# A change to a kernel

A Trainium2 kernel in raw Bass. Each change is traced through the code before it is run; then its result is given, and at the end why.

## The inputs

From the reference program:

~~~python
kernel_name = 'mk_flamingo_gated_d4_seqx_r8_de5c3e'
~~~

The reference program's inputs, by name, type and shape:

~~~text
x: float32 [32, 64, 256]
ctx_2048: float32 [32, 64, 256]
mask_BxSxS2_ff0: float32 [32, 64, 64]
g_xattn: float32 [4]
g_ffn: float32 [4]
L0_xattn_w: float32 [256]
L0_xattn_u: float32 [256]
L0_ffn_Wg: float32 [704, 256]
L0_ffn_Wu: float32 [704, 256]
L0_ffn_Wd: float32 [256, 704]
L0_ffn_Wr: float32 [8, 256]
L0_ffn_Ag: float32 [8, 16, 256]
L0_ffn_Bg: float32 [8, 704, 16]
L0_ffn_Au: float32 [8, 16, 256]
L0_ffn_Bu: float32 [8, 704, 16]
L0_ffn_Ad: float32 [8, 16, 704]
L0_ffn_Bd: float32 [8, 256, 16]
L1_ffn_w_gate_up: float32 [2048, 256]
L1_ffn_w_proj: float32 [256, 1024]
L2_xattn_wq: float32 [256, 256]
L2_xattn_bq: float32 [256]
L2_xattn_wk: float32 [256, 256]
L2_xattn_bk: float32 [256]
L2_xattn_wv: float32 [256, 256]
L2_xattn_bv: float32 [256]
L2_xattn_wo: float32 [256, 256]
L2_xattn_bo: float32 [256]
L2_ffn_gate_w: float32 [1024, 256]
L2_ffn_gate_b: float32 [1024]
L2_ffn_val_w: float32 [1024, 256]
L2_ffn_val_b: float32 [1024]
L2_ffn_out_w: float32 [256, 1024]
L2_ffn_out_b: float32 [256]
L3_xattn_Wq: float32 [64, 64]
L3_xattn_bq: float32 [64]
L3_xattn_Wk: float32 [64, 64]
L3_xattn_bk: float32 [64]
L3_xattn_Wv: float32 [64, 64]
L3_xattn_bv: float32 [64]
L3_xattn_Wo: float32 [64, 64]
L3_xattn_bo: float32 [64]
L3_ffn_W1: float32 [1024, 256]
L3_ffn_W2: float32 [256, 1024]
L3_ffn_W3: float32 [1024, 256]
~~~

## The kernel

This version passes the check below. Parts that the changes do not touch are left out, as marked.

~~~python
import concourse.bass as bass
from concourse import mybir
from contextlib import ExitStack
F32 = mybir.dt.float32
BF16 = mybir.dt.bfloat16
F16 = mybir.dt.float16
I32 = mybir.dt.int32
ACT = mybir.ActivationFunctionType
ALU = mybir.AluOpType
AX = mybir.AxisListType.X
P = 128
BATCH, SEQ, DIM = 32, 64, 256
TOK = BATCH * SEQ
TILES = TOK // P
BT = 4
BLOCKS = TILES // BT
BTOK = BT * P
BB = BTOK // SEQ
KC = DIM // P
# ... lines 20 to 25 left out
FF1 = FF2 = FF3 = 1024
# ... lines 27 to 30 left out
PHASE = {n: i for i, n in enumerate(("wkv", "moe", "conv", "ternary", "attn2", "bit", "attn3", "had"))}
class Chain:
    def __init__(self, eng, sem):
        self.eng, self.sem, self.n, self.loop = eng, sem, 0, None
# ... lines 35 to 37 left out
    def hold(self, but=0):
# ... lines 39 to 44 left out
        self.loop, self.before = (i, links), self.n
# ... lines 46 to 49 left out
def flamingo_kernel(nc, a, out):
    ctx = ExitStack()
    with ctx:
        def sb(name, shape, dt=F32):
            return ctx.enter_context(nc.sbuf_tensor("sb_" + name, shape, dt))
        def sem(name):
            return ctx.enter_context(nc.semaphore(name))
        banks = ctx.enter_context(nc.psum_tensor("banks", [P, 8, 512], F32))
        bank = [banks[:, i, :] for i in range(8)]
# ... lines 59 to 71 left out
        work = sb("work", [P, 13 * 1024])
        shelf = sb("shelf", [P, 7456])
        raw = sb("raw", [P, 6144])
        def part(base, at, shape, dt=F32):
            size = 1
            for s in shape[1:]:
                size *= s
            words = size if dt == F32 else (size + 1) // 2
            v = base[0:shape[0], at:at + words]
            if dt != F32:
                v = v.bitcast(dt)
            names = "abcdef"[:len(shape) - 1]
            if len(names) > 1:
                v = v.rearrange(f"p ({' '.join(names)}) -> p {' '.join(names)}",
                                **{n: s for n, s in zip(names[1:], shape[2:])})
            return v, at + words
# ... lines 88 to 127 left out
        def merge(i):
            mean, m2 = [st[:, :, 1], st[:, :, 4]], [st[:, :, 2], st[:, :, 5]]
            if i == 0:
                nc.vector.tensor_tensor(mv[:, :, 0], mean[0], mean[1], ALU.add)
                nc.vector.tensor_tensor(mv[:, :, 1], mean[0], mean[1], ALU.subtract)
# ... lines 133 to 144 left out
        def norm_step(link, i, but=0):
# ... lines 146 to 150 left out
        def apply_statistics(b):
            for t in range(BT):
                ins = nc.vector.tensor_scalar(xn[:, t, :], x[:, BT * b + t, :],
                                              mv[:, t, 0:1], rs[:, t:t + 1], ALU.subtract, ALU.mult)
            ins.then_inc(xn_ready, 1)
        def normalise(link, b, step=None):
            if step in (None, 0):
                statistics(link, b)
            if step in (None, 1):
                rsqrt(link, ve[:, :], rs[:, :], nt[:, :], rs[:, :].bitcast(I32))
            if step in (None, 2):
                apply_statistics(b)
# ... lines 163 to 169 left out
        w_time, at = part(work, 0, [P, KC, BTOK])
        kT, at = part(work, at, [P, KC, BTOK])
        vT, at = part(work, at, [P, KC, BTOK])
        o_sh, at = part(work, at, [P, KC, BTOK + 1])
        p_sh, at = part(work, at, [P, KC, BTOK + 1])
        q_sh, at = part(work, at, [P, KC, BTOK + 1])
        gap, at = part(work, at, [P, KC, BTOK])
        a_old, at = part(work, at, [P, KC, BTOK])
        e_old, at = part(work, at, [P, KC, BTOK])
        a_new, at = part(work, at, [P, KC, BTOK])
        e_new, at = part(work, at, [P, KC, BTOK])
        ev_old, at = part(work, at, [P, KC, BTOK])
# ... lines 182 to 268 left out
        def wkv_vector(dve, link, ph):
            dve.wait_ge(x_rest_in, 16)
            def gaps(b, steps):
# ... lines 272 to 283 left out
                nc.vector.tensor_tensor(gap, o_sh[:, :, 0:BTOK], kT, ALU.subtract).then_inc(gap_ready, 1)
                if steps:
                    norm_step(link, 10)
            def block_(b, last):
                now = 0 if last else 1
# ... lines 289 to 294 left out
                if not last:
                    link.mark(tile_statistics((b + 2) % BLOCKS))
                dve.wait_ge(wkv_exp, 4 * b + 2)
                for c in range(KC):
# ... lines 299 to 302 left out
                    if not last:
# ... lines 304 to 306 left out
                    if not last:
# ... lines 308 to 311 left out
                if not last:
# ... lines 313 to 315 left out
                if not last:
# ... lines 317 to 321 left out
                if not last:
# ... lines 323 to 337 left out
        wgT, at = part(shelf, 0, [P, KC, FF0])
        wuT, at = part(shelf, at, [P, KC, FF0])
        wdT, at = part(shelf, at, [P, len(MC0), DIM])
        agT, at = part(shelf, at, [P, KC, ER])
        auT, at = part(shelf, at, [P, KC, ER])
        adT, at = part(shelf, at, [P, len(MC0), ER])
        bgT, at = part(shelf, at, [P, FF0])
        buT, at = part(shelf, at, [P, FF0])
        bdT, at = part(shelf, at, [P, DIM])
        wrT, at = part(shelf, at, [P, KC, E0])
        assert at <= 7456, at
        moe_xT, at = part(work, 0, [P, KC, BTOK])
        z, at = part(work, at, [P, 2, BTOK])
        zz, at = part(work, at, [P, 4, BTOK])
        mm, at = part(work, at, [P, 4, BTOK])
        sg, at = part(work, at, [P, 2, BTOK])
        hb, at = part(work, at, [P, 3, 2, BTOK])
        dd, at = part(work, at, [P, 2, BTOK])
        pr, at = part(work, at, [P, BT, E0])
        eq, at = part(work, at, [P, BT, E0])
        hot, at = part(work, at, [P, 4, BT, E0])
        hot_wide = hb[:, 1:3, :, :].rearrange("p v j (t r) -> p (v j) t r", t=BT)
        down8, at = part(work, at, [P, E0])
        rt, at = part(work, at, [P, 4, BT])
# ... lines 362 to 382 left out
        PLACE0 = {mv_: k for k, mv_ in enumerate(ORDER0)}
# ... lines 384 to 386 left out
        def moe_weights(sp):
            def two(dst, name):
                sp.dma_start(dst, a[name].rearrange("(c p) n -> p c n", p=P)).then_inc(moe_in, 16)
            full = NM - 1
            for dst, name in ((wgT, "wgT0"), (wuT, "wuT0"), (agT, "agT0"), (auT, "auT0")):
                two(dst, name)
            for dst, name in ((wdT, "wdT0"), (adT, "adT0")):
                sp.dma_start(dst[:, 0:full, :], a[name][0:full * P, :].rearrange("(c p) n -> p c n", p=P)).then_inc(moe_in, 16)
                sp.dma_start(dst[0:FF0 - full * P, full, :], a[name][full * P:FF0, :]).then_inc(moe_in, 16)
            for dst, name in ((bgT, "bg0"), (buT, "bu0"), (bdT, "bd0")):
                sp.dma_start(dst, a[name]).then_inc(moe_in, 16)
            sp.dma_start(wrT, a["wrT0"].rearrange("(c p) n -> p c n", p=P), allow_slow_non_contiguous=True).then_inc(moe_in, 16)
        MOE_DMAS = 12
        def moe_tensor(pe, ph):
            def gate_up(b, m, v):
                m0, ms = MC0[m]
                g, u = bank[2 * (m % 2)][0:ms, :], bank[2 * (m % 2) + 1][up_rows(m), :]
                if v == 0:
                    both = [(dst, w, c) for dst, w in ((g, wgT), (u, wuT)) for c in range(KC)]
                    if ms < P:
                        both = [(dst, w, c) for c in range(KC) for dst, w in ((g, wgT), (u, wuT))]
                    for dst, w, c in both:
                        ins = nc.tensor.matmul(dst, w[:, c, m0:m0 + ms], moe_xT[:, c, :],
                                               start=c == 0, stop=c == KC - 1, skip_group_check=True)
                else:
                    for dst, w, k in ((g, bgT, v - 1), (u, buT, v + 1)):
                        ins = nc.tensor.matmul(dst, w[:, m0:m0 + ms], zz[:, k, :],
# ... lines 414 to 432 left out
            def block_(b, last):
# ... lines 434 to 439 left out
                for k, w in enumerate((agT, auT)):
# ... lines 441 to 469 left out
                if not last:
# ... lines 471 to 483 left out
        def moe_scalar(act, link, ph):
            def silu(b, k):
                m, v = ORDER0[k]
                ms = MC0[m][1]
                act.wait_ge(moe_gu, 18 * b + k + 1)
                if k >= 2:
                    act.wait_ge(moe_h, 18 * b + k - 1)
                nc.scalar.activation(sg[0:ms, m % 2, :], bank[2 * (m % 2)][0:ms, :], ACT.Silu).then_inc(moe_silu, 1)
            with act.Fori(0, BLOCKS) as b:
# ... lines 493 to 502 left out
                silu(b, 0)
                silu(b, 1)
                act.wait_ge(hot_turned, b + 1)
                for k in range(4):
                    nc.scalar.activation(mm[:, k, :], bank[4 + k][:, :], ACT.Copy, scale=2.0).then_inc(mm_ready, 1)
                    if k == 1:
                        silu(b, 2)
                for k in range(3, 18):
                    silu(b, k)
        def moe_vector(dve, link, ph):
            def wide(v):
                return v.unsqueeze(2).broadcast_to([P, BT, E0])
            def gated(b, k):
                m, v = ORDER0[k]
                ms = MC0[m][1]
                dve.wait_ge(moe_silu, 18 * b + k + 1)
                if m >= 2:
                    dve.wait_ge(moe_down, NM * b + m - 1)
                nc.vector.tensor_tensor(hb[0:ms, v, m % 2, :], sg[0:ms, m % 2, :],
                                        bank[2 * (m % 2) + 1][up_rows(m), :], ALU.mult).then_inc(moe_h, 1)
            ternary_clip(dve, link)
            for b in range(BLOCKS):
# ... lines 525 to 530 left out
                nc.vector.tensor_tensor(pr, lg, wide(rt[:, 0, :]), ALU.subtract).then_inc(shifted, 1)
# ... lines 532 to 535 left out
                d8 = down8.unsqueeze(1).broadcast_to([P, BT, E0])
# ... lines 537 to 548 left out
                nc.vector.tensor_copy(
                    hot_wide.rearrange("p k t (e r) -> p (k t) e r", e=E0),
                    hot.rearrange("p k t e -> p (k t) e").unsqueeze(3).broadcast_to([P, 4 * BT, E0, R0])
                ).then_inc(hot_ready, 1)
                gated(b, 0)
                gated(b, 1)
                dve.wait_ge(z_ready, b + 1)
                for choice in range(2):
                    dve.wait_ge(mm_ready, 4 * b + choice + 1)
                    if choice == 1:
                        link(nc.vector.tensor_tensor(mm[:, 1, :], mm[:, 1, :], mm[:, 0, :], ALU.subtract))
# ... lines 560 to 562 left out
                for k in range(2, 18):
                    gated(b, k)
                    if k == 5:
                        dve.wait_ge(moe_turned, b + 1)
                        normalise(link, (b + 1) % BLOCKS)
                    elif k == 11 and b < 3:
                        ternary_levels(link, b)
                    elif k == 17 and b < 3:
# ... lines 571 to 581 left out
        xg, at = part(work, 0, [P, G1, BB * W1])
        xg = xg.rearrange("p g (b s) -> p g b s", b=BB)
        yT, at = part(work, at, [P, 2, BTOK])
        assert at <= 13 * 1024, at
        xn_twice, at = part(work, at, [P, BT, G1, P])
# ... lines 587 to 594 left out
        def conv_tensor(pe, ph):
# ... lines 596 to 603 left out
            def block_(b, last):
# ... lines 605 to 616 left out
                if not last:
# ... lines 618 to 651 left out
        def conv_vector(dve, link, ph):
            link(nc.vector.memset(xg[:, :, :, 0:PAD], 0.0))
            nc.vector.memset(xg[SEQ:P, :, :, W1 - 1:W1], 0.0).then_inc(pad_ready, 1)
            def twice(b):
                dve.wait_ge(xn_ready, BLOCKS * ph + b + 1)
                nc.vector.tensor_copy(
                    xn_twice.rearrange("p t g (w i) -> p (t g) w i", w=2),
                    xn[:, :, :].rearrange("p t (g i) -> p (t g) i", g=G1).unsqueeze(2).broadcast_to([P, BT * G1, 2, SEQ])
# ... lines 660 to 666 left out
            def block_(b, last):
                dve.wait_ge(twice_ready, b + 1)
                normalise(link, (b + 1) % BLOCKS)
                if not last:
# ... lines 671 to 689 left out
        late = sb("late", [P, 8192])
        w_abs, at = part(late, 0, [P, PARTS1], BF16)
        w_mean, at = part(late, at, [P, PARTS1], BF16)
        w_tmp, at = part(late, at, [P, 2 * FF1], BF16)
        w_flag, at = part(late, at, [P, 2 * FF1], BF16)
# ... lines 695 to 733 left out
        def ternary_signs(act):
            for n, dst in enumerate(tern_dsts):
                ins = nc.scalar.activation(dst, raw[:, n * 2 * FF1:(n + 1) * 2 * FF1], ACT.Sign)
# ... lines 737 to 746 left out
        def ternary_quantise(dve, link, n):
            lo, hi = n * 2 * FF1, (n + 1) * 2 * FF1
            w = w_abs[:, lo:hi]
            link(nc.vector.tensor_tensor(w_tmp, w_tmp, w, ALU.subtract))
# ... lines 751 to 757 left out
        x_hi, at = part(work, 0, [P, KC, BTOK], F16)
        x_lo, at = part(work, at, [P, KC, BTOK], F16)
        sg1, at = part(work, at, [P, 2, BTOK])
        h1, at = part(work, at, [P, 4, BTOK])
        h1s, at = part(work, at, [P, 4, BTOK])
        h1q, at = part(work, at, [P, BTOK])
        rms, at = part(work, at, [P, BT])
        inv1, at = part(work, at, [P, BT])
        nt1, at = part(work, at, [P, BT])
# ... lines 767 to 776 left out
        def ternary_tensor(pe, ph):
            pe.wait_ge(tern_ready, 1)
            def gate_up(b, m):
                if m >= 2:
                    pe.wait_ge(t_h, MC * b + m - 1)
                for half in range(2):
                    for c in range(KC):
                        for n, xs in enumerate((x_hi, x_lo)):
# ... lines 785 to 809 left out
            def block_(b, last):
                pe.wait_ge(t_lo, b + 1)
                gate_up(b, 0)
                for m in range(1, MC):
# ... lines 814 to 816 left out
                    if m == MC - 1 and not last:
# ... lines 818 to 839 left out
        def ternary_vector(dve, link, ph):
            def low(b):
                dve.wait_ge(t_hi, b + 1)
                for c in range(KC):
                    ins = nc.vector.tensor_tensor(x_lo[:, c, :], bank[c], x_hi[:, c, :], ALU.subtract)
# ... lines 845 to 852 left out
            def block_(b, last):
                for m in range(MC):
# ... lines 855 to 859 left out
                    if 1 <= m <= 3:
                        normalise(link, (b + 1) % BLOCKS, step=m - 1)
# ... lines 862 to 864 left out
                if not last:
# ... lines 866 to 882 left out
        w1T, at = part(shelf, 3360, [P, KC, FF3])
        w3T, at = part(shelf, at, [P, KC, FF3])
# ... lines 885 to 887 left out
        w2b, _ = part(late, 5632, [P, KC, FF3])
# ... lines 889 to 893 left out
        def had_sync(sp):
            for dst, name in ((w1T, "w1T3"), (w3T, "w3T3")):
                sp.dma_start(dst, a[name].rearrange("(c p) n -> p c n", p=P)).then_inc(had_in, 16)
        def had_first(sp):
            sp.dma_start(w2n, a["w2_3"].rearrange("(c p) n -> p c n", p=P)).then_inc(w2_in, 16)
        def had_butterflies(pool, link, ph):
            pool.wait_ge(w2_in, 16)
            pool.wait_ge(tern_ready, 1)
            for n in range(20):
# ... lines 903 to 908 left out
                src, dst = (w2n, w2b) if n // 2 % 2 == 0 else (w2b, w2n)
                def pairs(v):
                    return v.rearrange("p c (n two h) -> p (c n) two h", two=2, h=1 << n // 2)
                ins = nc.gpsimd.tensor_tensor(pairs(dst)[:, :, n % 2, :], pairs(src)[:, :, 0, :],
                                              pairs(src)[:, :, 1, :], (ALU.add, ALU.subtract)[n % 2])
# ... lines 914 to 917 left out
        xT3, at = part(work, 0, [P, KC, BTOK])
        sg3, at = part(work, at, [P, 2, BTOK])
        h3, at = part(work, at, [P, 4, BTOK])
# ... lines 921 to 927 left out
        def had_tensor(pe, ph):
            def gate_up(b, m):
                if m >= 2:
                    pe.wait_ge(f_h, MC * b + m - 1)
                for half, w in enumerate((w1T, w3T)):
# ... lines 933 to 950 left out
            def block_(b, last):
                pe.wait_ge(f_xT, b + 1)
                gate_up(b, 0)
                for m in range(1, MC):
# ... lines 955 to 958 left out
                    if m == MC - 1 and not last:
# ... lines 960 to 995 left out
        def had_vector(dve, link, ph):
            with dve.Fori(0, BLOCKS) as b:
                link.enter(b, LN_LINKS)
                dve.wait_ge(f_turned, b + 1)
                for m in range(MC):
# ... lines 1001 to 1005 left out
                    if 1 <= m <= 3:
                        normalise(link, (b + 1) % BLOCKS, step=m - 1)
# ... lines 1008 to 1017 left out
        def quantise(link, src, mid, dst, factor, least, qs=qs, top=None, scales=None):
# ... lines 1019 to 1030 left out
            return nc.vector.tensor_scalar(dst, mid, -ROUND, 127.0, ALU.add, ALU.min)
        wqT2, at = part(shelf, 0, [P, KC, DIM], BF16)
        woT2, at = part(shelf, at, [P, KC, DIM], BF16)
        wkT2, at = part(shelf, at, [P, KC, DIM])
        wvT2, at = part(shelf, at, [P, KC, DIM])
        sq_b, at = part(shelf, at, [P, DIM])
        so_b, at = part(shelf, at, [P, DIM])
        bv_b, at = part(shelf, at, [P, DIM])
        bo_b, at = part(shelf, at, [P, DIM])
        bk_c, at = part(shelf, at, [P, KC])
        bq_c, at = part(shelf, at, [P, KC])
        ws, at = part(shelf, at, [P, 2, KC])
        wr, at = part(shelf, at, [P, 2, KC])
        assert at <= 3360, at
        w_nat, _ = part(late, 5632, [P, 2, KC, DIM])
        w_int, _ = part(late, 5632 + 1024, [P, 2, KC, DIM], BF16)
        diag, _ = part(late, 5632 + 1536, [P, 2, KC, P])
        q_mid, at = part(late, 5632, [P, BT, DIM])
        q_int, at = part(late, at, [P, BT, DIM], BF16)
        q_intT, at = part(late, at, [P, KC, BTOK], BF16)
        o_intT, at = part(late, at, [P, KC, BTOK], BF16)
# ... lines 1052 to 1054 left out
        o_mid, at = part(work, 0, [P, BT, DIM])
        o_int, at = part(work, at, [P, BT, DIM], BF16)
        qT2, at = part(work, at, [P, KC, BTOK])
        kT2, at = part(work, at, [P, KC, BTOK])
        ctd, at = part(work, at, [P, KC, BB * 2 * SEQ])
        km, at = part(work, at, [P, 2, 2 * 8 * SEQ])
        vm, at = part(work, at, [P, 2, 2, H2 // 2, VW])
        sc, at = part(work, at, [P, 2, H2, SEQ])
        pt2, at = part(work, at, [P, H2 // 2, P])
        m2, at = part(work, at, [P, 2, H2])
        ctk, at = part(work, at, [P, KC, BTOK])
# ... lines 1066 to 1100 left out
        def attn2_sync(sp, ph):
            sp.wait_ge(x_done, updated(min(ph, 2), 0))
            for dst, n in ((wkT2, "wkT2"), (wvT2, "wvT2")):
                sp.dma_start(dst, a[n].rearrange("(c p) n -> p c n", p=P)).then_inc(a2_in, 16)
            for dst, n in ((bv_b, "bv2"), (bo_b, "bo2")):
                sp.dma_start(dst, a[n].rearrange("(o n) -> o n", o=1).broadcast_to([P, DIM])).then_inc(a2_in, 16)
            for dst, n in ((bk_c, "bk2"), (bq_c, "bq2")):
                sp.dma_start(dst, a[n]).then_inc(a2_in, 16)
            sp.wait_ge(fwht_ready, 1)
            for k, n in enumerate(("wq2", "wo2")):
# ... lines 1111 to 1166 left out
        def attn2_prep_scalar(act):
            act.wait_ge(w2_step, 2)
            for k, (dst, scl) in enumerate(((wqT2, sq_b), (woT2, so_b))):
                nc.scalar.activation(dst.rearrange("p c n -> p (c n)"), bf_bank(k)[:, 0:KC * DIM], ACT.Copy)
                ins = nc.scalar.activation(scl, bank[2 + k][:, 0:DIM], ACT.Copy)
            ins.then_inc(a2_w_ready, 1)
        def attn2_tensor(pe, ph):
# ... lines 1174 to 1250 left out
            def block_(b, last):
# ... lines 1252 to 1255 left out
                for t in range(BT):
                    if t + 1 < BT:
                        scores(b, t + 1)
                    elif not last:
# ... lines 1260 to 1265 left out
                if not last:
# ... lines 1267 to 1271 left out
                if not last:
# ... lines 1273 to 1284 left out
        def attn2_scalar(act, link, ph):
# ... lines 1286 to 1290 left out
            def ints(b, turned, dst, i, ready):
                act.wait_ge(turned, b + 1)
                nc.scalar.activation(dst.rearrange("p c n -> p (c n)"), bf_bank(i), ACT.Copy).then_inc(ready, 1)
# ... lines 1294 to 1303 left out
            def block_(b, last):
# ... lines 1305 to 1315 left out
                if not last:
# ... lines 1317 to 1319 left out
                if not last:
# ... lines 1321 to 1327 left out
        def attn2_gpsimd(pool, link, ph):
            pool.wait_ge(bo_ready, 1)
            with pool.Fori(0, BLOCKS) as b:
                pool.wait_ge(k2_ready, b + 1)
                for t in range(BT):
                    for hf in range(2):
                        if t > 0:
                            pool.wait_ge(scored, 2 * (BT * b + t - 1) + hf + 1)
                        for k in range(2):
                            keys = kT2[:, hf, t * P + k * SEQ:t * P + (k + 1) * SEQ]
                            ins = nc.gpsimd.tensor_tensor(km_[:, hf, k, :, :],
                                                          keys.unsqueeze(1).broadcast_to([P, 8, SEQ]),
                                                          hm2.unsqueeze(2).broadcast_to([P, 8, SEQ]), ALU.mult)
                        ins.then_inc(km_ready, 1)
                    if t == 1:
                        xs = x[:, bass.ds(BT * b, BT), :]
                        nc.gpsimd.tensor_tensor(xs, xs, bo_b.unsqueeze(1).broadcast_to([P, BT, DIM]),
                                                ALU.add).then_inc(bo_added, 1)
        def attn2_vector(dve, link, ph):
            dve.wait_ge(masks_in, 16)
            def shifted_scores(b, t, step=None):
# ... lines 1349 to 1351 left out
                for hf in range(2):
                    s = sc[:, t % 2, 8 * hf:8 * hf + 8, :]
                    ins = nc.vector.scalar_tensor_tensor(
                        out=s, in0=bank[2 * (t % 2) + hf].rearrange("p (h k) -> p h k", h=8), scalar=D2 ** -0.5,
                        in1=mask[:, bass.ds(BT * b + t, 1), :].broadcast_to([P, 8, SEQ]), op0=ALU.mult, op1=ALU.add)
# ... lines 1357 to 1365 left out
                nc.vector.tensor_tensor(s, s, m2[:, 0, :].unsqueeze(2).broadcast_to([P, H2, SEQ]),
                                        ALU.subtract).then_inc(sc_shift, 1)
# ... lines 1368 to 1383 left out
            def second(b, t, step=None):
# ... lines 1385 to 1390 left out
                nc.vector.tensor_tensor(
                    o_mid[:, t, :].rearrange("p (n w d) -> p n w d", w=2, d=D2),
                    o[:, :, 0:2 * D2].rearrange("p n (w d) -> p n w d", w=2),
                    m2[:, 1, :].rearrange("p (n w) -> p n w", w=2).unsqueeze(3).broadcast_to([P, H2 // 2, 2, D2]),
# ... lines 1395 to 1408 left out
            def block_(b, last):
                shifted_scores(b, 0)
                own_values(b, 0)
                for t in range(BT):
# ... lines 1413 to 1419 left out
                    elif t == 2:
                        norm_step(link, 10)
                        link.hold()
                        normalise(link, (b + 1) % BLOCKS, step=2)
                        if not last:
# ... lines 1425 to 1427 left out
                if not last:
# ... lines 1429 to 1432 left out
                xs = x[:, bass.ds(BT * b, BT), :]
                nc.vector.tensor_tensor(xs, xs, o_mid, ALU.add).then_inc(x_done, 1)
            query_ints(0)
            queries(0)
            with dve.Fori(0, BLOCKS - 1) as b:
                link.enter(b, ATTN2_LINKS + LN_LINKS)
                block_(b, False)
            link.leave(BLOCKS - 1)
            block_(BLOCKS - 1, True)
        ATTN2_LINKS = 17
# ... lines 1443 to 1452 stand in the diff
        assert at <= 5632, at
        gam_part = sb("gam_part", [P, 3])
        to_whole = sb("to_whole", [P, 2])
        tok_scale = sb("tok_scale", [P, 2, 2, BT])
        bit_raw_in = sem("bit_raw_in")
        bit_b_in = sem("bit_b_in")
        b_split = sem("b_split")
        gam_step = sem("gam_step")
        bit_w_ready = sem("bit_w_ready")
        def bit_sync(sp):
            sp.wait_ge(tern_ready, 1)
# ... lines 1464 to 1476 stand in the diff
            nc.vector.tensor_reduce(out=gam_part[:, k:k + 1], in_=raw[:, k * 2048:(k + 1) * 2048], axis=AX,
                                    op=ALU.add, apply_absolute_value=True).then_inc(gam_step, 1)
        def bit_prep_vector(dve, link):
            dve.wait_ge(gam_step, 4)
            link(nc.vector.tensor_scalar(gam, bank[0][:, 0:3], 1.0 / (FF2 * DIM), 1e-5, ALU.mult, ALU.max))
# ... lines 1482 to 1493 stand in the diff
            pe.wait_ge(gam_step, 3)
            nc.tensor.matmul(bank[0][:, 0:3], ones[:, :], gam_part[:, :], start=True, stop=True).then_inc(gam_step, 1)
            pe.wait_ge(gam_step, 5)
        bit_dsts = (gwT[:, 0, :, :], gwT[:, 1, :, :], owT)
        def bit_quantise(link, k):
            w = raw[:, k * 2048:(k + 1) * 2048]
            link(nc.scalar.activation(w, w, ACT.Identity, bias=to_whole[:, 0:1], scale=gamr[:, k:k + 1]))
            nc.scalar.activation(bit_dsts[k].rearrange("p c n -> p (c n)"), w, ACT.Sign,
                                 bias=to_whole[:, 1:2]).then_inc(bit_w_ready, 1)
        b_mid, at = part(work, 0, [P, BT, DIM])
# ... lines 1504 to 1510 stand in the diff
        bh, at = part(work, at, [P, 2, FF2])
        bh_int, at = part(work, at, [P, 2, FF2], BF16)
        bh_intT, at = part(work, at, [P, 2, MC, P], BF16)
        hmax, at = part(work, at, [P, BT])
        BIT_END = part(work, at, [P, BT])[1]
        hrec, at = part(work, at, [P, BT])
        assert at <= 13 * 1024, at
        b_int_ready = sem("b_int_ready")
        b_turned = sem("b_turned")
        b_intT_ready = sem("b_intT_ready")
        b_gv = sem("b_gv")
        r_parts_ready = sem("r_parts_ready")
# ... lines 1523 to 1529 stand in the diff
        bh_intT_ready = sem("bh_intT_ready")
        b_out = sem("b_out")
        out_read = sem("out_read")
        ob_ready = sem("ob_ready")
        ob_added = sem("ob_added")
        def bit_tensor(pe, ph):
# ... lines 1536 to 1554 stand in the diff
                    pe.wait_ge(bh_intT_ready, BT * (b - 1) + 2)
                for c in range(KC):
                    for t in range(BT):
                        ins = nc.tensor.transpose(bf_bank(6)[:, c * BTOK + t * P:c * BTOK + (t + 1) * P],
                                                  b_int[:, t, c * P:(c + 1) * P], ident_h[:, :])
                ins.then_inc(b_turned, 1)
            def turn_parts(b):
                pe.wait_ge(r_parts_ready, b + 1)
                pe.wait_ge(b_intT_ready, 2 * b + 1)
                for t in range(BT):
                    ins = nc.tensor.transpose(bf_bank(6)[0:len(SPLITS2), t * P:(t + 1) * P], r_parts[:, t, :], ident_h[:, :])
                ins.then_inc(b_turned, 1)
            def turn_gated(b, t):
                pe.wait_ge(bh_int_ready, BT * b + t + 1)
# ... lines 1569 to 1574 left out
                                              ident_h[:, :])
                ins.then_inc(bh_turned, 1)
            def project(b, t):
                pe.wait_ge(bh_intT_ready, BT * b + t + 1)
                if t == 0:
                    pe.wait_ge(x_done, updated(ph, b))
                else:
                    pe.wait_ge(out_read, (BT - 1) * b + t)
                for m in range(MC):
                    ins = nc.tensor.matmul(bank[7][:, (t % 2) * DIM:(t % 2 + 1) * DIM], bh_intT[:, t % 2, m, :],
                                           owT[:, m, :], start=m == 0, stop=m == MC - 1)
# ... lines 1586 to 1592 stand in the diff
                gate_value(b, 0, 1)
                gate_value(b, 1, 0)
                gate_value(b, 1, 1)
                if b > 0:
                    turn_gated(b - 1, 2)
                gate_value(b, 2, 0)
                if b > 0:
                    turn_gated(b - 1, 3)
                    project(b - 1, 2)
                gate_value(b, 2, 1)
# ... lines 1603 to 1624 left out
        def bit_scalar(act, link, ph):
# ... lines 1626 to 1628 left out
            def rows(b):
                act.wait_ge(b_turned, 2 * b + 2)
                nc.scalar.activation(r_rows, bf_bank(6)[0:len(SPLITS2), 0:BTOK], ACT.Copy).then_inc(b_intT_ready, 1)
            def scaled(b, t):
                act.wait_ge(hrec_ready, BT * b + t + 1)
                nc.scalar.activation(bh[:, t % 2, :], bh[:, t % 2, :], ACT.Identity, bias=to_whole[:, 0:1],
                                     scale=hrec[:, t:t + 1]).then_inc(h_rounded, 1)
            def silu(b, t, f):
                n = 8 * b + 2 * t + f
                if n >= 2:
                    act.wait_ge(bh_ready, n - 1)
                act.wait_ge(b_gv, n + 1)
                nc.scalar.activation(bg[:, f, :], bank[2 * ((2 * t + f) % 3)], ACT.Silu,
                                     scale=tok_scale[:, b % 2, 0, t:t + 1]).then_inc(b_silu, 1)
# ... lines 1643 to 1650 left out
            for b in range(BLOCKS):
                silu(b, 0, 0)
                if b > 0:
                    scaled(b - 1, 3)
                silu(b, 0, 1)
                silu(b, 1, 0)
                silu(b, 1, 1)
                if b > 0:
                    turned(b - 1, 2)
                scaled(b, 0)
# ... lines 1661 to 1668 stand in the diff
                    ints(b + 1)
                silu(b, 3, 0)
                if b + 1 < BLOCKS:
                    rows(b + 1)
                silu(b, 3, 1)
                scaled(b, 2)
            scaled(BLOCKS - 1, 3)
            turned(BLOCKS - 1, 2)
            turned(BLOCKS - 1, 3)
        def bit_gpsimd(pool, link, ph):
            def inverse_parts(b):
                pool.wait_ge(b_int_ready, b + 1)
                one = ones[:, 0:1].unsqueeze(2)
                link(nc.gpsimd.tensor_tensor(r_parts[:, :, 0:3], qr[:, :].unsqueeze(2).broadcast_to([P, BT, 3]),
                                             one.broadcast_to([P, BT, 3]), ALU.mult))
                link(nc.gpsimd.tensor_tensor(r_rest, qr[:, :], r_parts[:, :, 0], ALU.subtract))
# ... lines 1685 to 1699 stand in the diff
            inverse_parts(0)
# ... lines 1701 to 1717 stand in the diff
        def bit_vector(dve, link, ph):
# ... lines 1719 to 1732 stand in the diff
                link(nc.vector.tensor_reduce(out=hmax[:, j], in_=h, axis=AX, op=ALU.max, apply_absolute_value=True))
                link(nc.vector.tensor_scalar(hmax[:, j], hmax[:, j], 1e-5, 1.0 / 127.0, ALU.max, ALU.mult))
                link(nc.vector.reciprocal(hrec[:, j], hmax[:, j]))
                nc.vector.tensor_scalar(hmax[:, j], hmax[:, j], gam[:, 2:3], None, ALU.mult).then_inc(hrec_ready, 1)
            def to_ints(b, t):
                g = BT * b + t
                dve.wait_ge(h_rounded, g + 1)
                if g >= 2:
                    dve.wait_ge(bh_turned, g - 1)
                nc.vector.tensor_scalar(bh_int[:, t % 2, :], bh[:, t % 2, :], -ROUND, 127.0,
                                        ALU.add, ALU.min).then_inc(bh_int_ready, 1)
# ... lines 1744 to 1750 left out
                    out=xs, in0=bank[7][:, (t % 2) * DIM:(t % 2 + 1) * DIM], scalar=hmax[:, t:t + 1],
                    in1=xs, op0=ALU.mult, op1=ALU.add).then_inc(x_done if t == BT - 1 else out_read, 1)
            def ints(b):
                dve.wait_ge(xn_ready, BLOCKS * ph + b + 1)
                if b > 0:
                    dve.wait_ge(b_turned, 2 * b)
                quantise(link, xn[:, :, :], b_mid, b_int, 1.0 / 127.0, 1e-5, top=True,
                         scales=tok_scale[:, b % 2, :, :]).then_inc(b_int_ready, 1)
            ints(0)
            for b in range(BLOCKS):
# ... lines 1761 to 1799 stand in the diff
            measure(last, 3)
            to_ints(last, 3)
            finish(last, 1)
            early_rotate(dve, 2)
            finish(last, 2)
            early_rotate(dve, 3)
            finish(last, 3)
        C3 = DIM
        PAIRS3 = ((0, 0), (0, 1), (0, 2), (1, 0), (1, 1), (2, 0))
        RUNS3 = ((0, 3, 0), (3, 2, 1), (5, 1, 2))
# ... lines 1810 to 1813 left out
        bd, at = part(late, 5632, [P, 6, P])
        rope, at = part(late, at, [P, 4, C3])
        bv3, at = part(late, at, [P, P])
        b3, at = part(late, at, [P, 5])
        bo3g, at = part(late, at, [P, 1])
        assert at <= 8192, at
        qS, at = part(raw, 0, [P, BT, H3, C3], BF16)
        ra3, at = part(raw, at, [P, 2, C3])
        rb3, at = part(raw, at, [P, 2, C3])
        parts3, at = part(raw, at, [P, 3, 2, C3], BF16)
        assert at <= 6144, at
        rest3, rest3_end = part(work, BIT_END, [P, 2, C3])
        pt3, at = part(work, 0, [P, 2, 2, 2 * C3])
        mx3, at = part(work, at, [P, 2, 2, H3])
        mm3, at = part(work, at, [P, 2, 2, 2, 2, HALF], BF16)
        mT3, at = part(work, at, [4 * HALF, 2, C3], BF16)
        rc3, at = part(work, at, [P, 2, 4, HALF])
        KS_AT = 9 * 1024
        assert at <= BIT_END and rest3_end <= KS_AT, (at, rest3_end)
        kS, at = part(work, KS_AT, [P, BT, H3, C3], BF16)
        assert at <= 13 * 1024, at
        vv0, at = part(shelf, 0, [P, 2, 4, VROW])
        oT3, at = part(shelf, at, [P, C3])
        on3, at = part(shelf, at, [P, 2, P])
        assert at <= 3360, at
        vv1, at = part(late, 0, [P, 2, 4, VROW])
        cs3, at = part(late, at, [P, BT, C3])
        osb3, at = part(late, at, [P, 2 * C3])
# ... lines 1842 to 1858 left out
        m_ready = sem("m_ready")
        m_turned = sem("m_turned")
        s2_done = sem("s2_done")
        exp3 = sem("exp3")
        pv3_done = sem("pv3_done")
        o_copied = sem("o_copied")
        o_turned = sem("o_turned")
        on_turned = sem("on_turned")
        out3_done = sem("out3_done")
        EARLY3 = ((4, 0, 0), (5, 0, 1), (0, 1, 0), (1, 1, 1))
# ... lines 1869 to 1876 stand in the diff
                pe.wait_ge(ctx_in, 16)
            for h in range(2):
                ins = nc.tensor.matmul(bank[i][:, h * C3:(h + 1) * C3], bd[:, 2 * z + h, :],
                                       (xn, ctx_nat)[z][:, m, :], start=True, stop=True)
            ins.then_inc((p3_q, p3_k)[z], 1)
        def early_rotate(dve, k):
            i, m, z = EARLY3[k]
            if k == 0:
                dve.wait_ge(a3_in, 16 * A3_DMAS)
            rotate3(dve, m, z, bank[i])
        def rotate3(dve, m, z, src):
# ... lines 1888 to 1890 left out
            for k, tmp in enumerate((ra3, rb3)):
# ... lines 1892 to 1895 left out
        def split3(pool, link, z, m, used):
            if not isinstance(m, int) or m >= 1:
                pool.wait_ge(parts_out[z], 48 * m)
            one = ones[:, 0:1].broadcast_to([P, C3])
# ... lines 1900 to 1903 left out
            link(nc.gpsimd.tensor_tensor(rest3[:, z, :], ra3[:, z, :], p[0], ALU.subtract))
            link(nc.gpsimd.tensor_tensor(p[1], rest3[:, z, :], one, ALU.mult))
            nc.gpsimd.tensor_tensor(p[2], rest3[:, z, :], p[1], ALU.subtract).then_inc(parts_ready[z], 1)
        def attn3_sync(sp):
# ... lines 1908 to 1912 left out
            for k in range(2):
                rows = stack_rows(k, MROW + 2)
                sp.dma_start(kS[rows.stop - 2:rows.stop, :, :, :].rearrange("p i h (n c) -> p (i h n) c", c=SEQ),
                             groups[0:2, 0:SEQ].unsqueeze(1).broadcast_to([2, BT * H3 * C3 // SEQ, SEQ])).then_inc(a3_in, 16)
# ... lines 1917 to 1919 left out
            for k in range(2):
                sp.dma_start(bv3[:, k * SEQ:(k + 1) * SEQ],
                             a["bv3"].rearrange("(o n) -> o n", o=1).broadcast_to([P, SEQ])).then_inc(a3_in, 16)
# ... lines 1923 to 1939 left out
        def misc_before(n, step):
# ... lines 1941 to 1943 left out
            return START3 + sum(has_step(i, s) for i in range(n + 1) for p, s in enumerate(STEPS3) if (i, p) < (n, place))
        def stack_rows(k, rows):
            return slice(k * SEQ, k * SEQ + rows)
        def attn3_tensor(pe, ph):
# ... lines 1948 to 2009 left out
            def finish(n, step):
# ... lines 2011 to 2020 left out
                elif step == 3:
# ... lines 2022 to 2026 left out
            def small(n, b, t, step):
# ... lines 2028 to 2030 left out
                elif step == 5:
                    turn_largest(n + 1, 0, used)
                elif step == 7:
                    turn_largest(n, 1, used)
                elif step == 6:
# ... lines 2036 to 2042 left out
            def tile_(b, t):
                n = BT * b + t
                for h in range(H3):
# ... lines 2046 to 2050 left out
                    elif has_step(n, 1):
# ... lines 2052 to 2119 left out
        def attn3_dmas(sp, ph):
            def stack(z, m, i):
                sp.wait_ge(parts_ready[z], m + 1)
                for c0, n, s in RUNS3:
                    src = parts3[:, s:s + 1, 0, :] if z == 0 else parts3[:, 0:n, 1, :]
                    sp.dma_start(scratch[z, i % 2, c0:c0 + n].rearrange("c k d h t -> (k d h) c t"),
                                 src.broadcast_to([P, n, C3])).then_inc(parts_out[z], 16)
# ... lines 2127 to 2146 left out
        def attn3_gpsimd(pool, link, ph):
            def split(z, m, used):
                split3(pool, link, z, m, used)
            def contexts(b):
                nc.gpsimd.tensor_tensor(cs3, ctx_nat[:, bass.ds(BT * b, BT), :],
                                        ones[:, 0:1].unsqueeze(2).broadcast_to([P, BT, C3]), ALU.mult).then_inc(cs_ready, 1)
# ... lines 2153 to 2175 left out
        def attn3_vector(dve, link, ph):
# ... lines 2177 to 2196 left out
            def split_largest(m, half):
# ... lines 2198 to 2202 left out
                nc.vector.scalar_tensor_tensor(out=mm[:, :, :, 1, :], in0=mx, scalar=-1.0, in1=mm[:, :, :, 0, :],
                                               op0=ALU.mult, op1=ALU.subtract).then_inc(m_ready, 1)
                dve.wait_ge(m_ready, 2 * m + half + 1)
            def divide(m):
# ... lines 2207 to 2211 left out
                for tc in range(2):
                    for u in range(2):
                        own = slice(2 * u, 2 * u + 2)
                        ins = nc.vector.tensor_tensor(
                            on3[:, tc, :].rearrange("p (k u h c) -> p u k h c", k=2, u=2, h=HALF)[:, u, :, :, :],
                            o[:, tc, own, 0:HALF * D3].rearrange("p k (h c) -> p k h c", h=HALF),
                            rc3[:, tc, own, :].unsqueeze(3).broadcast_to([P, 2, HALF, D3]), ALU.mult)
                ins.then_inc(misc_read, 1)
            def update(m, used, done):
# ... lines 2221 to 2226 left out
                if done:
# ... lines 2228 to 2230 left out
            def tile_(b, t):
                n = BT * b + t
                for h in range(H3):
                    step = STEPS3[h]
                    if has_step(n, step):
                        if step in (0, 2):
                            rotate(n + (2, 3)[step // 2], step // 2)
                        elif step == 1:
                            divide(n - 1)
                        elif step == 4:
                            update(n - 1, misc_before(n, 4), t == 0)
                        elif step == 6:
# ... lines 2243 to 2249 left out
                    if t == 1 and h in (1, 3, 5):
                        if h == 1:
                            dve.wait_ge(p3_q, BT * b + BT)
                        normalise(link, (b + 1) % BLOCKS, h // 2)
# ... lines 2254 to 2272 left out
        def _(sp):
# ... lines 2274 to 2277 left out
            for i, n in enumerate(("g_xattn", "g_ffn")):
                g = a[n].rearrange("(o n) -> o n", o=1).broadcast_to([P, 4])
# ... lines 2280 to 2344 left out
        def _(dve):
# ... lines 2346 to 2351 left out
            normalise(link, 0)
# ... lines 2353 to 2362 left out
def layouts(inputs):
# ... lines 2364 to 2385 left out
    d = {
# ... lines 2387 to 2404 left out
        "gb2": i["L2_ffn_gate_b"], "vb2": i["L2_ffn_val_b"], "ob2": i["L2_ffn_out_b"],
# ... lines 2406 to 2425 left out
~~~

## The check

Each version is built for the chip and then run in the instruction-level simulator with its race detector on. The run must end, and the outputs must be finite and agree with the reference within bounds. A version can fail by a data race, a semaphore race, a deadlock, NaN or inf, wrong values, a read of memory that it has not written, or a refusal by the build. The simulator fills memory that was never written with NaN and refuses most reads of bytes that still belong to an earlier tile.

## Change 1, to the kernel above

~~~diff
--- before.py
+++ after.py
@@ -1443,10 +1443,9 @@
         SPLITS2 = ((0, 0), (0, 1), (0, 2), (1, 0), (1, 1), (2, 0))
         gwT, at = part(late, 0, [P, 2, KC, FF2], BF16)
         owT, at = part(late, at, [P, MC, DIM], BF16)
-        b_rows, at = part(late, at, [len(SPLITS2), FF2], BF16)
-        b_flat, at = part(late, at, [P, FF2 // P])
-        b_parts, at = part(late, at, [P, 3, FF2 // P], BF16)
-        vb_b, at = part(late, at, [P, FF2])
+        b_rows, at = part(late, at, [len(SPLITS2), 2, FF2], BF16)
+        b_flat, at = part(late, at, [P, 2, FF2 // P])
+        b_parts, at = part(late, at, [P, 2, 3, FF2 // P], BF16)
         ob_b, at = part(late, at, [P, DIM])
         gam, at = part(late, at, [P, 3])
         gamr, at = part(late, at, [P, 3])
@@ -1464,13 +1463,14 @@
             for k, (n, c) in enumerate((("gwT2", KC), ("vwT2", KC), ("owT2", MC))):
                 sp.dma_start(raw[:, k * 2048:(k + 1) * 2048].rearrange("p (c n) -> p c n", c=c),
                              a[n].rearrange("(c p) n -> p c n", p=P)).then_inc(bit_raw_in, 16)
-            sp.dma_start(b_flat, a["gb2"].rearrange("(p n) -> p n", p=P)).then_inc(bit_b_in, 16)
-            for dst, n, w in ((vb_b, "vb2", FF2), (ob_b, "ob2", DIM)):
-                sp.dma_start(dst, a[n].rearrange("(o n) -> o n", o=1).broadcast_to([P, w])).then_inc(bit_b_in, 16)
+            for k, n in enumerate(("gb2", "vb2")):
+                sp.dma_start(b_flat[:, k, :], a[n].rearrange("(p n) -> p n", p=P)).then_inc(bit_b_in, 16)
+            sp.dma_start(ob_b, a["ob2"].rearrange("(o n) -> o n", o=1).broadcast_to([P, DIM])).then_inc(bit_b_in, 16)
         def bit_rows(sp):
             sp.wait_ge(b_split, 1)
             for j, (_, piece) in enumerate(SPLITS2):
-                sp.dma_start(b_rows[j:j + 1, :], b_parts[:, piece, :]).then_inc(bit_b_in, 16)
+                for k in range(2):
+                    sp.dma_start(b_rows[j:j + 1, k, :], b_parts[:, k, piece, :]).then_inc(bit_b_in, 16)
         def bit_sums(k):
             if k == 0:
                 nc.vector.wait_ge(bit_raw_in, 48)
@@ -1482,12 +1482,13 @@
             nc.vector.reciprocal(gamr, gam).then_inc(gam_step, 1)
             dve.wait_ge(gam_step, 5)
             dve.wait_ge(bit_b_in, 48)
-            link(nc.vector.tensor_scalar(b_flat, b_flat, gamr[:, 0:1], None, ALU.mult))
+            for k in range(2):
+                link(nc.vector.tensor_scalar(b_flat[:, k, :], b_flat[:, k, :], gamr[:, k:k + 1], None, ALU.mult))
             for piece in range(3):
-                ins = nc.vector.tensor_copy(b_parts[:, piece, :], b_flat)
+                ins = nc.vector.tensor_copy(b_parts[:, :, piece, :], b_flat)
                 if piece < 2:
                     link(ins)
-                    link(nc.vector.tensor_tensor(b_flat, b_flat, b_parts[:, piece, :], ALU.subtract))
+                    link(nc.vector.tensor_tensor(b_flat, b_flat, b_parts[:, :, piece, :], ALU.subtract))
                 else:
                     ins.then_inc(b_split, 1)
         def bit_prep_tensor(pe):
@@ -1504,7 +1505,6 @@
         b_int, at = part(work, at, [P, BT, DIM], BF16)
         b_intT, at = part(work, at, [P, KC, BTOK], BF16)
         bg, at = part(work, at, [P, 2, 512])
-        bv, at = part(work, at, [P, 2, 512])
         r_rest, at = part(work, at, [P, BT])
         r_parts, at = part(work, at, [P, BT, len(SPLITS2)], BF16)
         r_rows, at = part(work, at, [len(SPLITS2), BTOK], BF16)
@@ -1523,7 +1523,7 @@
         hrec_ready = sem("hrec_ready")
         h_rounded = sem("h_rounded")
         b_silu = sem("b_silu")
-        bv_ready = sem("bv_ready")
+        b_value = sem("b_value")
         bh_ready = sem("bh_ready")
         bh_int_ready = sem("bh_int_ready")
         bh_turned = sem("bh_turned")
@@ -1536,19 +1536,22 @@
             pe.wait_ge(bit_w_ready, 3)
             def gate_value(b, t, f):
                 n = 2 * t + f
-                for done in (b_silu, bv_ready):
-                    if n >= 3:
-                        pe.wait_ge(done, 8 * b + n - 2)
-                    elif b > 0:
-                        pe.wait_ge(done, 8 * (b - 1) + (7, 8, 6)[n])
+                if n >= 3:
+                    pe.wait_ge(bh_ready, 8 * b + n - 2)
+                elif b > 0:
+                    pe.wait_ge(bh_ready, 8 * (b - 1) + (7, 8, 6)[n])
                 for k in range(2):
                     for c in range(KC):
                         nc.tensor.matmul(bank[2 * (n % 3) + k], b_intT[:, c, t * P:(t + 1) * P],
-                                         gwT[:, k, c, f * 512:(f + 1) * 512], start=c == 0, stop=k == 1 and c == KC - 1)
+                                         gwT[:, k, c, f * 512:(f + 1) * 512], start=c == 0, stop=False)
                 if n == 0:
                     pe.wait_ge(b_intT_ready, 2 * b + 2)
-                nc.tensor.matmul(bank[2 * (n % 3)], r_rows[:, t * P:(t + 1) * P],
-                                 b_rows[:, f * 512:(f + 1) * 512], start=False, stop=True).then_inc(b_gv, 1)
+                for k in range(2):
+                    ins = nc.tensor.matmul(bank[2 * (n % 3) + k], r_rows[:, t * P:(t + 1) * P],
+                                           b_rows[:, k, f * 512:(f + 1) * 512], start=False, stop=True)
+                    if k == 0:
+                        ins.then_inc(b_gv, 1)
+                ins.then_inc(b_value, 1)
             def turn_ints(b):
                 pe.wait_ge(b_int_ready, b + 1)
                 if b > 0:
@@ -1586,7 +1589,7 @@
                 ins.then_inc(b_out, 1)
             pe.wait_ge(x_done, updated(ph, 0))
             turn_ints(0)
-            pe.wait_ge(bit_b_in, 48 + 16 * len(SPLITS2))
+            pe.wait_ge(bit_b_in, 48 + 32 * len(SPLITS2))
             turn_parts(0)
             for b in range(BLOCKS):
                 gate_value(b, 0, 0)
@@ -1661,8 +1664,8 @@
                 if b > 0:
                     turned(b - 1, 3)
                 scaled(b, 1)
+                silu(b, 2, 0)
                 turned(b, 0)
-                silu(b, 2, 0)
                 silu(b, 2, 1)
                 turned(b, 1)
                 if b + 1 < BLOCKS:
@@ -1685,15 +1688,8 @@
                 link(nc.gpsimd.tensor_tensor(r_parts[:, :, 3:5], r_rest.unsqueeze(2).broadcast_to([P, BT, 2]),
                                              one.broadcast_to([P, BT, 2]), ALU.mult))
                 nc.gpsimd.tensor_tensor(r_parts[:, :, 5], r_rest, r_parts[:, :, 3], ALU.subtract).then_inc(r_parts_ready, 1)
-            def product(b, t, f):
-                g = BT * b + t
-                if f == 0 and g >= 2:
-                    pool.wait_ge(bh_int_ready, g - 1)
-                pool.wait_ge(b_silu, 2 * g + f + 1)
-                pool.wait_ge(bv_ready, 2 * g + f + 1)
-                nc.gpsimd.tensor_tensor(bh[:, t % 2, f * 512:(f + 1) * 512], bg[:, f, :], bv[:, f, :],
-                                        ALU.mult).then_inc(bh_ready, 1)
             def add_bias(b):
+                pool.wait_ge(bh_ready, 8 * b + 4)
                 xs = x[:, bass.ds(BT * b, BT), :]
                 nc.gpsimd.tensor_tensor(xs, xs, ob_b.unsqueeze(1).broadcast_to([P, BT, DIM]),
                                         ALU.add).then_inc(ob_added, 1)
@@ -1701,17 +1697,9 @@
             attn3_consts(pool, link, ph + 1)
             pool.wait_ge(ob_ready, 1)
             for b in range(BLOCKS):
-                product(b, 0, 0)
-                product(b, 0, 1)
-                product(b, 1, 0)
-                product(b, 1, 1)
                 add_bias(b)
-                product(b, 2, 0)
-                product(b, 2, 1)
                 if b + 1 < BLOCKS:
                     inverse_parts(b + 1)
-                product(b, 3, 0)
-                product(b, 3, 1)
             split3(pool, link, 0, 0, 0)
             split3(pool, link, 1, 0, 1)
             split3(pool, link, 0, 1, 2)
@@ -1719,14 +1707,16 @@
             dve.wait_ge(bit_b_in, 48)
             nc.vector.tensor_scalar(ob_b, ob_b, gates[:, 6:7], None, ALU.mult).then_inc(ob_ready, 1)
             link(nc.vector.tensor_scalar(gam[:, 2:3], gam[:, 2:3], gates[:, 6:7], None, ALU.mult))
-            def value(b, t, f):
-                n = 8 * b + 2 * t + f
-                if n >= 2:
-                    dve.wait_ge(bh_ready, n - 1)
-                dve.wait_ge(b_gv, n + 1)
+            def gated(b, t, f):
+                n, g = 8 * b + 2 * t + f, BT * b + t
+                if f == 0 and g >= 2:
+                    dve.wait_ge(bh_int_ready, g - 1)
+                dve.wait_ge(b_silu, n + 1)
+                dve.wait_ge(b_value, n + 1)
                 nc.vector.scalar_tensor_tensor(
-                    out=bv[:, f, :], in0=bank[2 * ((2 * t + f) % 3) + 1], scalar=tok_scale[:, b % 2, 1, t:t + 1],
-                    in1=vb_b[:, f * 512:(f + 1) * 512], op0=ALU.mult, op1=ALU.add).then_inc(bv_ready, 1)
+                    out=bh[:, t % 2, f * 512:(f + 1) * 512], in0=bank[2 * ((2 * t + f) % 3) + 1],
+                    scalar=tok_scale[:, b % 2, 1, t:t + 1], in1=bg[:, f, :],
+                    op0=ALU.mult, op1=ALU.mult).then_inc(bh_ready, 1)
             def measure(b, t):
                 dve.wait_ge(bh_ready, 8 * b + 2 * t + 2)
                 h, j = bh[:, t % 2, :], slice(t, t + 1)
@@ -1761,39 +1751,39 @@
                 after = (b + 1) % BLOCKS
                 if b > 0:
                     finish(b - 1, 0)
-                    value(b - 1, 3, 0)
-                    value(b - 1, 3, 1)
+                    gated(b - 1, 3, 0)
+                    gated(b - 1, 3, 1)
                 normalise(link, after, step=0)
                 if b > 0:
                     to_ints(b - 1, 2)
-                value(b, 0, 0)
+                gated(b, 0, 0)
                 if b > 0:
                     measure(b - 1, 3)
-                value(b, 0, 1)
-                normalise(link, after, step=1)
+                gated(b, 0, 1)
+                measure(b, 0)
                 if b > 0:
                     to_ints(b - 1, 3)
                     finish(b - 1, 1)
-                value(b, 1, 0)
-                value(b, 1, 1)
-                measure(b, 0)
+                gated(b, 1, 0)
+                normalise(link, after, step=1)
+                gated(b, 1, 1)
                 measure(b, 1)
+                to_ints(b, 0)
                 if b > 0:
                     finish(b - 1, 2)
-                value(b, 2, 0)
-                to_ints(b, 0)
                 normalise(link, after, step=2)
                 to_ints(b, 1)
+                gated(b, 2, 0)
                 if b + 1 < BLOCKS:
                     ints(b + 1)
-                value(b, 2, 1)
+                gated(b, 2, 1)
                 if b > 0:
                     finish(b - 1, 3)
                 measure(b, 2)
             last = BLOCKS - 1
             finish(last, 0)
-            value(last, 3, 0)
-            value(last, 3, 1)
+            gated(last, 3, 0)
+            gated(last, 3, 1)
             early_rotate(dve, 0)
             to_ints(last, 2)
             early_rotate(dve, 1)
@@ -1869,8 +1859,7 @@
         PH3 = PHASE["attn3"]
         def early_project(pe, k):
             i, m, z = EARLY3[k]
-            for done in (b_silu, bv_ready):
-                pe.wait_ge(done, 8 * (BLOCKS - 1) + 6 + k // 2)
+            pe.wait_ge(bh_ready, 8 * (BLOCKS - 1) + 6 + k // 2)
             if k == 0:
                 pe.wait_ge(xn_ready, BLOCKS * PH3 + 1)
                 pe.wait_ge(a3_in, 16 * A3_DMAS)
~~~

### Trace

1. Hunks in order.
- `late`: `b_rows`, `b_flat`, `b_parts` gain an axis of 2; `vb_b` goes.
- `bit_sync`/`bit_rows`: two small bias loads plus `ob_b`, then 12 row DMAs, all on `bit_b_in`.
- `bit_prep_vector`: both biases scaled and split.
- `work`: `bv` goes, so `r_rest` and everything after it drops 1024 words, `BIT_END` included.
- Semaphores: `b_value` replaces `bv_ready`.
- `gate_value`: waits on `bh_ready`; a bias matmul into each of the two banks; `b_gv`, then `b_value`.
- PE waits for `48 + 32 * len(SPLITS2)`.
- ACT: `silu(b, 2, 0)` moves before `turned(b, 0)`.
- Pool: `product` goes; `add_bias` gets a wait on `bh_ready`.
- DVE: `gated` replaces `value`; the block order is rearranged.
- `early_project` waits on `bh_ready` alone.

2. Space in `late`, in words: gwT 2048, owT 1024 (3072), b_rows 2·1024 bf16 = 1024 (4096), b_flat 16, b_parts 24, ob_b 256, gam and gamr 6, total 4398. The old total was 4890, so the new extent stays inside the old one and `assert at <= 5632, at` holds.

3. Space in `work`: b_mid 1024, b_int 1536, b_intT 2048, bg 3072, r_rest 3076, r_parts 3088, r_rows 3344, bh 5392, bh_int 6416, bh_intT 7440, hmax 7444, BIT_END 7448. `hrec` takes 7444 to 7448, and `rest3` 7448 to 7960, below KS_AT = 9216. With H3 = 8 and HALF = 4 (the steps 0 to 7 suggest it; the constants are left out), pt3 through rc3 end near 2400, well below 7448. The asserts hold.

4. Do the moved buffers hit live attn2 data? `r_rest` now lies over kT2 (2560–3584), `bh` over kT2 and ctd, and `hmax` over km (5632–7680). The first writer there is `inverse_parts(0)`, behind `b_int_ready` 1. That comes from `ints(0)`, which DVE issues after attn2's last `xs, xs, o_mid` add. That add depends on the scores and on the contexts of the last block, hence on the reads of km, kT2 and ctd. The dependence chain closes it.

5. Bias DMAs. Three loads give 48, which is what `dve.wait_ge(bit_b_in, 48)` needs. Row DMAs start only after `b_split`, itself behind that wait, so 48 cannot be met by a row DMA. Twelve more give 48 + 192 = 240 = 48 + 32·6, the full sum. Each moves [128, 8] to [1, 1024], 1024 elements both ways. All 6·2 rows of `b_rows` are written before the first matmul.

6. Split arithmetic. `b_flat[:, k, :]` is scaled by `gamr[:, k:k+1]`, after gam_step 5. The copies and subtracts use [P, 2, 8] on both sides, and each dependent pair is linked. The value bank is now psum + r·vb/gam1, later scaled by `tok_scale[..., 1, t]`. The filling of tok_scale is left out; the old `value` used that entry as the value's scale, and the gate already cancels in this way with entry 0. The values agree.

7. PSUM groups. For n = 0 banks 0 and 1 open with `start=c == 0`; the bias matmuls then add with start=False, bank 0 before bank 1. Each group has its own bank, so neither clears the other's bits. ACT reads bank 0 after `b_gv` while PE may write bank 1: different banks, so no collision by the PSUM page. DVE reads the odd bank only after `b_value`.

8. Bank reuse. `bh_ready` is incremented by `gated` alone, in order n = 0, 1, ... across blocks. Each `gated` waits on `b_silu` n+1 and reads the value bank itself, so one increment proves both banks read. n = 3 waits for 8b+1 (entry 0, bank 0). n = 7 waits for 8b+5 (entry 4, bank 2). In the next block n = 0, 1, 2 wait for 7, 8, 6: entries 6, 7, 5, on banks 0, 2, 4. `early_project` k = 0, 1 waits for 30 (entry 5, banks 4, 5) and k = 2, 3 for 31 (entry 6, banks 0, 1). All match.

9. Operands of `gated`: one PSUM tensor, one SBUF tensor `bg`, one fp32 pointer scalar, fp32 output to SBUF. Legal on VectorE, with a single PSUM input.

10. `bg` reuse: silu n waits for `bh_ready` n-1, thus for entry n-2 in the same slot f. `bh` reuse: gated(b,2,0), g = 4b+2, waits for `bh_int_ready` 4b+1, from `to_ints(b, 0)`, issued earlier in that block. gated(b,0,0) needs to_ints(b-1,2), and gated(b,1,0) needs to_ints(b-1,3); both stand before. gated(b-1,3,0) needs to_ints(b-1,1), from the block before. No self-wait on a later instruction.

11. `measure(b, 0)` moved earlier: does it overwrite hmax[0] or hrec[0] in use? `finish(b - 1, 0)` is first in the block, and to_ints(b-1,0) waited on `h_rounded`, so ACT had read hrec[0]. measure(b,1) follows finish(b-1,1); measure(b,2) follows finish(b-1,2). The order of hrec_ready stays 4b (t = 3 of the old block), 4b+1, 4b+2, 4b+3.

12. Deadlock, middle block b = 1.
- gated(1,0,0) needs silu(1,0,0), which needs bh_ready 7, given by gated(0,3,0) just before.
- gated(1,0,1) needs ACT past scaled(0,3), which needs measure(0,3), issued before it.
- PE n = 3 needs bh_ready 9, then turn_gated(0,2) needs to_ints(0,2), issued. ACT turned(0,2) then scaled(1,0) follow, so to_ints(1,0) proceeds.
- finish(0,2) needs PE n = 4 (bh_ready 10), turn_gated(0,3) and project(0,2), which needs finish(0,1): all issued before.
- gated(1,2,0) needs silu(1,2,0). ACT now reaches it after scaled(1,1), without waiting for turned(1,0).
- gated(1,2,1) needs turned(1,0), hence turn_gated(1,0) on PE, which needs to_ints(1,0): done. PE lines after gate_value(b,2,1) are left out; n = 6 and 7 need bh_ready 12 and 13, both met before gated(1,2,1).
- turn_ints(2) needs `ints(2)`, issued before gated(1,2,1), and turned(1,1).

No cycle appears.

13. First and last trips. With b = 0 the waits with g < 2 or b > 0 vanish, and the same chain runs. After block 3, gated(3,3,0) follows finish(3,0) and gives 31, before any early_rotate.

14. Pool. What did the removed products order? `add_bias(b)` writes x of block b; `bh_ready` 8b+4 comes from DVE after block b's statistics were applied in block b-1. inverse_parts(b+1) rewrites r_parts: `b_int_ready` b+2 follows `dve.wait_ge(b_turned, 2 * b)` with b+1 in place of b, so turn_parts(b) is finished. tok_scale slot (b+1)%2 is rewritten by ints(b+1) after gated(b-1,3,1), which waited for the silu reading that slot.

15. `r_rows` has a new reader, the k = 1 matmul. rows(b+1) waits for `b_turned` 2b+4. The position of turn_parts(b+1) on PE is left out; the k = 1 matmul sits directly behind the existing k = 0 one in PE's in-order stream, and nothing can come between them. No printed line opens a gap.

16. Weighing: no fault found. The riskiest new access is `gated` writing `bh`, closed by `dve.wait_ge(bh_int_ready, g - 1)`, with the value bank's reuse closed by `pe.wait_ge(bh_ready, 8 * b + n - 2)`. The remaining risk lies in the left-out PE order. The forecast is a pass.

Verdict before the run: it passes the check (chance of passing: 88 in 100).

### Result

The version passed the check. It also gave the right result on a Trainium2 chip.

## Why change 1 passed

A near version failed with a data race:

~~~text
RaceCondition: Single-core race (core 0)
WRITE(sb_work) without proper synchronization with prior op READ(sb_work) which is DVE instruction #1278, but this WRITE is only synchronized with DVE instructions through #1277.
Prior Instruction I-8999 : DVE TensorScalarPtr wait:S[h_rounded]>=1 out=[dt.bfloat16@sb_work_set+10784:[[26624, 128], [1, 1024]]] in=[dt.float32@sb_work_set+3344:[[13312, 128], [1, 1024]], -12582912, 127] op0=AluOpType.add reverse0=False op1=AluOpType.min reverse1=False apply_transpose=False is_tensor_scalar_addr=False is_scalar_tensor_tensor=False is_tensor_tensor_scan=False negate_second_output=False  update:S[bh_int_ready]++1
[cut]
~~~

From that version to this one:

~~~diff
--- before.py
+++ after.py
@@ -1709,5 +1709,7 @@
             link(nc.vector.tensor_scalar(gam[:, 2:3], gam[:, 2:3], gates[:, 6:7], None, ALU.mult))
             def gated(b, t, f):
-                n = 8 * b + 2 * t + f
+                n, g = 8 * b + 2 * t + f, BT * b + t
+                if f == 0 and g >= 2:
+                    dve.wait_ge(bh_int_ready, g - 1)
                 dve.wait_ge(b_silu, n + 1)
                 dve.wait_ge(b_value, n + 1)
~~~

The weakest place is the reuse of `bh`. DVE both reads it in `to_ints` and rewrites it two tiles later in `gated`, and the removed Pool `product` carried the wait between them. The change re-creates that wait on DVE: `dve.wait_ge(bh_int_ready, g - 1)` under `if f == 0 and g >= 2`. For `gated(0, 2, 0)`, g is 2, so it waits for 1, the increment of `to_ints(0, 0)`.

The near version lacks those lines. Its message prints the earlier read: wait `S[h_rounded]>=1`, input at 3344 (`bh`), output at bf16 10784, which is word 5392 (`bh_int`). That is `to_ints(0, 0)`. The write is not printed; it is likely `gated(0, 2, 0)`.

Its other waits reach back only to DVE #1277, likely the last instruction of `measure(0, 1)`: its `hrec_ready` lets ACT run `scaled(b, 1)`, and `silu(b, 2, 0)` now comes straight after, before `turned(b, 0)`. So `b_silu` does not cover #1278.

If the unprinted write is that `gated`, the message gives the rule: the checker wants a synchronised order even between two DVE instructions. Whether the near version would go wrong on a chip was not run.

The trace in hindsight. The forecast was right. Step 10 decided it: gated(b,2,0), with g = 4b+2, waits for `bh_int_ready` 4b+1, from `to_ints(b, 0)` issued earlier in that block. Step 16 named the same access and line as the riskiest. The message's offsets 3344 and 10784 (bf16, so word 5392) agree with step 3's layout.



Step 3 took H3 = 8 as a guess; step 6 relied on an unseen filling of `tok_scale`; steps 12 and 15 rested on left-out PE lines after `gate_value(b, 2, 1)`. The pass shows that the simulator met no deadlock, race or wrong value there, and the chip run gave the right result.

To carry over. When work moves from Pool to DVE, carry over each wait that the removed block held on its output buffer, even if the reader of that buffer is now on the same engine. Check too whether a reordered ACT instruction removed an indirect ordering.
